# A change to a kernel

A Trainium2 kernel in raw Bass. Each change is traced through the code before it is run; then its result is given, and at the end why.

## The inputs

From the reference program:

~~~python
kernel_name = 'mk_hybrid_d1_jaxref_r8_65fd55'
~~~

The reference program's inputs, by name, type and shape:

~~~text
L0_attn_a_x: float32 [4, 1024, 128]
L0_attn_a_conv_w: float32 [128, 1, 4]
L0_attn_a_conv_b: float32 [128]
L0_attn_a_qk_w: float32 [256, 128]
L0_attn_a_v_w: float32 [256, 128]
L0_attn_a_g_w: float32 [256, 128]
L0_attn_a_g_b: float32 [256]
L0_attn_a_o_w: float32 [128, 256]
L0_attn_a_ln_g: float32 [128]
L0_attn_a_ln_b: float32 [128]
L0_attn_a_freqs: float32 [16, 16]
L0_attn_a_gamma: float32 [16, 1, 1]
L0_attn_b_Wq: float32 [128, 128]
L0_attn_b_Wk: float32 [128, 128]
L0_attn_b_Wv: float32 [128, 128]
L0_attn_b_Wo: float32 [128, 128]
L0_ffn_wqkv: float32 [2, 128, 1536]
L0_ffn_q_scale: float32 [2, 64]
L0_ffn_k_scale: float32 [2, 64]
L0_ffn_wo: float32 [2, 512, 128]
L0_ffn_ln_g: float32 [2, 128]
L0_ffn_ln_b: float32 [2, 128]
L0_ffn_w1: float32 [2, 128, 682]
L0_ffn_b1: float32 [2, 682]
L0_ffn_w2: float32 [2, 341, 128]
L0_ffn_b2: float32 [2, 128]
~~~

## The kernel

This version passes the check below. Parts that the changes do not touch are left out, as marked.

~~~python
import math
from contextlib import ExitStack
import concourse.bass as bass
from concourse import mybir
P = 128
NB, T = 4, 1024
NT = T // P
# ... lines 8 to 13 stand in the diff
AX_X = mybir.AxisListType.X
DEPTH = 2
NH, DH = 8, 64
INNER = NH * DH
NPAIR = NH // 2
WIN = 64
WK = P + WIN
HID_DIM = P * 4 * 2 // 3
NHC = 3
HC = -(-HID_DIM // NHC)
# ... lines 24 to 28 left out
CT = 2
TABLES = 1 + 10 * CT + 1
# ... lines 31 to 38 stand in the diff
MAX_SPLIT = 4
TURN_SLOT = 5
class Count:
    def __init__(self, sem, per, credit=0):
        self.sem, self.per, self.credit = sem, per, credit
    def at(self, g, k):
        return g * self.per + (self.credit + k)
def allocators(nc, ctx, prefix):
    def sb(name, shape, dt=F32):
        return ctx.enter_context(nc.sbuf_tensor(prefix + name, shape, dt))
    def ps(name, shape, dt=F32):
        return ctx.enter_context(nc.psum_tensor(prefix + name, shape, dt))
    def sem(name):
        return nc.alloc_semaphore(prefix + name)
    return sb, ps, sem
class Norm:
    def __init__(self, sem, keep, chunks, banks, dst, rs, sq):
        self.keep, self.chunks, self.banks = keep, chunks, banks
        self.dst, self.rs, self.sq = dst, rs, sq
# ... lines 58 to 105 left out
def ffn_stage(nc, d, keep, stage):
    X, ident, identb = keep["X"], keep["ident"], keep["identb"]
    with nc.cleanup_on_exit(), ExitStack() as ctx:
        sb, ps, sem = allocators(nc, ctx, f"ffn{stage}_")
# ... lines 110 to 116 left out
        COLS = sb("COLS", [P, DEPTH, 3])
        QS = sb("QS", [P, DEPTH, 2, DH])
# ... lines 119 to 127 left out
        QK = sb("QK", [P, 2, 2, NPAIR, P])
# ... lines 129 to 132 left out
        NM = sb("NM", [P, 2, 2, NPAIR])
        DEN = sb("DEN", [P, 2, 2, NPAIR])
        RDEN = sb("RDEN", [P, 2, 2, NPAIR])
        PB = sb("PB", [P, 2, 2, NPAIR, P])
        PT = sb("PT", [P, 2, NPAIR, P])
        OT = sb("OT", [P, 2, NPAIR, NB, P])
        H2, SQ2, RS, HN = (sb(name, [P, NB * P]) for name in ("H2", "SQ2", "RS", "HN"))
        G = sb("G", [HC, NHC, NB * P])
        AG = sb("AG", [HC, NHC, NB * P])
        w0_ps, w1_ps, s_ps, m_ps = (ps(n, [P, 2, 512]) for n in ("w0", "w1", "s", "m"))
        nsq, nrs = [SQ2, H2], [RS, HN]
        s_set, s_qkv, s_qkv1, s_mlp_w, s_wo, s_w2, s_bias, s_folded, s_w1, s_rope, s_rope1, s_scaled, s_zero = (
# ... lines 145 to 153 left out
        scores, negmax, probs, rden, normed = (
            sem(n) for n in ("scores", "negmax", "probs", "rden", "normed"))
# ... lines 156 to 740 left out
def attn_a_stage(nc, d, keep):
    X, ident = keep["X"], keep["ident"]
    with nc.cleanup_on_exit(), ExitStack() as ctx:
        sb, ps, sem = allocators(nc, ctx, "attn_a_")
        XIN = sb("XIN", [P, NB, T])
        XN = sb("XN", [P, NB, PAD + T])
# ... lines 747 to 762 left out
        OUT = sb("OUT", [P, 2, CT, T])
# ... lines 764 to 767 left out
        XC = XIN
# ... lines 769 to 771 left out
        s_gamma, s_pos, s_ident, s_shared, s_w = (sem(n) for n in ("gamma", "pos", "ident", "shared", "w"))
        s_x = [sem(f"x{b}") for b in range(NB)]
        s_set, s_gp, s_tab, s_turns, s_trig, s_sin = (sem(n) for n in ("set", "gp", "tab", "turns", "trig", "sin"))
# ... lines 775 to 1071 left out
        def _(dve):
# ... lines 1073 to 1160 left out
            for w in WINDOWS:
                if w < NU:
# ... lines 1163 to 1172 left out
                    dve.tensor_tensor(A[:, :], cos[:, c, :], Q[:, PAD - 1:PAD - 1 + T], ALU.add).then_inc(kcos, 1)
# ... lines 1174 to 1185 left out
                if w < NU:
                    dve.wait_ge(avg, n + 1)
                    dve.wait_ge(s_ratio, c + 1)
                    dve.tensor_tensor_scan(M[:, :], rdecay[:, c, :], A[:, :], 0.0, ALU.mult, ALU.add).then_inc(summed, 1)
# ... lines 1190 to 1196 left out
def wait(eng, sem, value):
    if not isinstance(value, int) or value > 0:
        eng.wait_ge(sem, value)
def attn_b_stage(nc, d, keep):
    X = keep["X"]
    with nc.cleanup_on_exit(), ExitStack() as ctx:
        sb, ps, sem = allocators(nc, ctx, "attn_b_")
        XN = sb("XN", [P, NB, T])
        XE = sb("XE", [P, T])
# ... lines 1206 to 1231 stand in the diff
        NCH = NB * T // 512
        s_wq, s_wk, s_w, s_set, vq_set = sem("wq"), sem("wk"), sem("w"), sem("set"), sem("vq_set")
        n_centred, n_squared, n_var, n_ln, n_rstd, n_out = (sem("n_centred"), sem("n_squared"), sem("n_var"), sem("n_ln"),
# ... lines 1235 to 1241 stand in the diff
        s_load = [sem(f"load{i}") for i in range(RING)]
        s_rows = [sem(f"rows{i}") for i in range(2)]
        s_back = [[sem(f"back{half}_{i}") for i in range(2)] for half in range(2)]
        s1_mm, s1_read, maxima, parts = sem("s1_mm"), sem("s1_read"), sem("maxima"), sem("parts")
        s2_mm, probs, pv, vq = sem("s2_mm"), sem("probs"), sem("pv"), sem("vq")
# ... lines 1247 to 1282 stand in the diff
                if n == final_step(b):
# ... lines 1284 to 1293 stand in the diff
            return TA[:, w, :], TB[:, w, :]
        def rows_of(n, g):
# ... lines 1296 to 1303 stand in the diff
            for w, (s, names) in enumerate(((s_wq, ("WqT", "WqpT")), (s_wk, ("WkT", "WkpT")))):
                for i in range(2):
# ... lines 1306 to 1342 stand in the diff
                if b >= 2:
                    sp.wait_ge(s1_mm, s1_at["out", b - 2, half] + 1)
# ... lines 1345 to 1347 left out
                cols = slice(half * 512, (half + 1) * 512)
                for g in range(BG):
                    sp.dma_start(DA[rows_of(n, g), b % 2, cols], OS[32 * g + BD:32 * g + 2 * BD, n % 2, cols])\
                      .then_inc(s_back[half][n % 2], 16)
                if (n, half) != (NG - 1, 1):
                    for g in range(BG):
                        sp.dma_start(OA[rows_of(n, g), b % 2, cols], OS[32 * g:32 * g + BD, n % 2, cols])\
# ... lines 1355 to 1362 stand in the diff
            for w in range(2):
                store_parts(0, w)
            for m in range(1, RING):
# ... lines 1366 to 1369 left out
            for n in range(NG):
# ... lines 1371 to 1379 left out
                if n + RING < NG:
                    sp.wait_ge(s2_mm, last_exp(n, NT - 1) + 1)
# ... lines 1382 to 1388 left out
        def _(pe):
# ... lines 1390 to 1414 left out
            def value_product(b):
# ... lines 1416 to 1418 left out
                for t in range(NT):
                    last = pe.matmul(o_ps[t // 4][:, t % 4 * P:(t % 4 + 1) * P], XN[:, b, t * P:(t + 1) * P], Wv[:, :],
                                     start=True, stop=True)
                last.then_inc(v_mm, 1)
# ... lines 1423 to 1448 left out
            for c in range(4, 8):
                w, h = divmod(c - 4, 2)
                if c >= 6:
                    centre(c)
                for i in range(2):
# ... lines 1454 to 1505 stand in the diff
                if (n, j) == (0, 0):
                    pe.wait_ge(v_copied, 2 * NB)
# ... lines 1508 to 1517 stand in the diff
                                     stop=(j == 4 * half + 3), skip_group_check=True)
                last.then_inc(pv, 1)
            def output_unit(b, half):
                k = s1_at["out", b, half]
                wait(pe, s1_read, k - 1)
                pe.wait_ge(s_scaled, 2 * b + half + 1)
                pe.matmul(s1_ps[k % 2][:, :], Wo[:, :], OA[:, b % 2, half * 512:(half + 1) * 512],
                          start=True, stop=True).then_inc(s1_mm, 1)
            FIRST = first_units() - NT
            def step(n, first):
                for slot in range(NT):
                    m = max_group(n, slot)
# ... lines 1530 to 1561 stand in the diff
                                    projection_piece(k)
                        for half in halves:
# ... lines 1564 to 1569 left out
            first = 0
            for n in range(-2, NG + 1):
                first = step(n, first)
        @block.scalar
        def _(act):
            act.preload_act_table_set("natural_log_exp_and_others")
            def square(c):
# ... lines 1577 to 1579 left out
                act.activation(n_sq[:, c % 2, :], s1_ps[c % 2][:, :], ACT.Square).then_inc(n_squared, 1)
            def rstd(c):
# ... lines 1582 to 1584 left out
                act.activation(n_rs[:, c % 2, :], o_ps[c % 2][:, :], ACT.Ln, bias=keep["eps"][:, :]).then_inc(n_ln, 1)
                act.wait_ge(n_ln, c + 1)
                act.activation(n_rs[:, c % 2, :], n_rs[:, c % 2, :], ACT.Exp, scale=-0.5).then_inc(n_rstd, 1)
            def first_part(b, w):
                act.wait_ge(rsum, 2 * b + w + 1)
# ... lines 1590 to 1604 stand in the diff
            def copy_values(b):
                act.wait_ge(v_mm, b + 1)
# ... lines 1607 to 1616 left out
            for c in range(2, 4):
                square(c)
# ... lines 1619 to 1626 stand in the diff
                if c >= 6:
                    square(c)
                rstd(c)
            first_part(1, 0)
            copy_values(0)
# ... lines 1632 to 1639 stand in the diff
                hold(3, w)
            copy_values(3)
            act.wait_ge(n_out, NCH)
            def inverse(b, half):
                cols = slice(half * 512, (half + 1) * 512)
                for i in range(2):
                    act.wait_ge(s_back[half][i], 32 * BG * (2 * b + 2))
                act.activation(DA[:, b % 2, cols], DA[:, b % 2, cols], ACT.Ln).then_inc(s_lden, 1)
                act.wait_ge(s_lden, 2 * b + half + 1)
                act.activation(DA[:, b % 2, cols], DA[:, b % 2, cols], ACT.Exp, scale=-1.0).then_inc(s_rden, 1)
            def copy_out(n, half):
                act.wait_ge(pv, pv_at[n, 4 * half + 3, half] + 1)
                if n >= 2:
# ... lines 1653 to 1690 stand in the diff
            act.wait_ge(s1_mm, s1_at["out", NB - 3, 1] + 1)
            for g in range(BG):
                act.dma_start(OA[rows_of(NG - 1, g), (NB - 1) % 2, 512:], OS[32 * g:32 * g + BD, (NG - 1) % 2, 512:])\
                   .then_inc(s_back[1][(NG - 1) % 2], 16)
            for half in range(2):
# ... lines 1696 to 1709 stand in the diff
                dve.wait_ge((s_wq, s_wk)[w], 16 * 4)
                for i in range(2):
                    for h in range(2):
                        turn(0, w, i, h)
# ... lines 1714 to 1726 stand in the diff
                turn_and_add(w)
            remainder(0)
# ... lines 1729 to 1756 stand in the diff
                if m >= 2:
                    dve.wait_ge(s_rows[m % 2], 16 * (m // 2))
                dve.tensor_copy(MT[:, m % 2, :], s1_ps[k % 2][0:PARTS * BG * NT, 0:P]).then_inc(s1_read, 1)
            def scale(b, half):
                cols = slice(half * 512, (half + 1) * 512)
# ... lines 1762 to 1764 left out
            def output_unit(b, half):
                k = s1_at["out", b, half]
                dve.wait_ge(s1_mm, k + 1)
                x = X[:, b * T + half * 512:b * T + (half + 1) * 512]
                dve.tensor_tensor(x, s1_ps[k % 2][:, :], x, ALU.add).then_inc(s1_read, 1)
            for n in range(-2, NG + 1):
# ... lines 1771 to 1783 stand in the diff
                        if slot in (5, 6):
                            scale(b, slot - 5)
                if n == NG:
# ... lines 1787 to 1791 left out
                            output_unit(b, half)
# ... lines 1793 to 1799 stand in the diff
            pool.wait_ge(s_set, SETS)
            def add(b, w, a, c):
                pool.tensor_tensor(a, a, c, ALU.add).then_inc(rsum, 1)
            def turn_and_add(b, w):
                k = 4 * (b - 2) + 2 * w
                a, c = work_buffers(b, w)
                for i, at in enumerate((a, c)):
                    pool.wait_ge(held, k + i + 1)
                    pool.tensor_tensor(at, at, rope[:, 2 * w + i, :], ALU.mult).then_inc(rotated, 1)
# ... lines 1809 to 1827 stand in the diff
                    pool.wait_ge(pv, pv_at[m - 2, NT - 1, 1] + 1)
                pool.tensor_copy(VQ[:, m % 2, :, :, 0:BD].rearrange("p h t e -> p t h e"), VB[:, m, :, :, :])\
                    .then_inc(vq, 1)
            def offsets(m):
                i = m % 2
# ... lines 1833 to 1847 stand in the diff
            parts_of(1)
            turn_and_add(2, 0)
            values(0)
            def select_future(n, j):
                pool.wait_ge(probs, last_exp(n, j) + 1)
                at = PT[:, j % 2, :, 0:P]
# ... lines 1854 to 1875 left out
def output_stage(nc, out, keep):
    X, ident = keep["X"], keep["ident"]
    with nc.cleanup_on_exit(), ExitStack() as ctx:
        sb, ps, sem = allocators(nc, ctx, "out_")
        O = sb("O", [P, NB * NT, P])
        bank = [ps(f"bank{i}", [P, 512]) for i in range(4)]
# ... lines 1882 to 1885 left out
        def _(pe):
            for n in range(N):
                if n >= 4:
                    pe.wait_ge(s_copied, n - 3)
                for i in range(4):
                    at = (4 * n + i) * P
                    last = pe.transpose(bank[n % 4][:, i * P:(i + 1) * P], X[:, at:at + P], ident[:, :])
                last.then_inc(s_turned, 1)
        @block.vector
        def _(dve):
# ... lines 1896 to 1900 left out
        def _(sp):
# ... lines 1902 to 1907 left out
def network(nc, d, out):
    part = lambda name: {k[len(name) + 1:]: v for k, v in d.items() if k.startswith(name + "_")}
    shared = part("shared")
    with ExitStack() as ctx:
        sb = lambda name, shape, dt=F32: ctx.enter_context(nc.sbuf_tensor(name, shape, dt))
        keep = {"X": sb("X", [P, NB * T]), "ident": sb("ident", [P, P]), "identb": sb("identb", [P, P], BF16),
                "mean": sb("mean", [P, P]), "centre": sb("centre", [P, P]), "eps": sb("eps", [P, 1])}
        attn_a_stage(nc, {**shared, **part("attn_a")}, keep)
        ffn_stage(nc, {**shared, **part("ffn")}, keep, 0)
        attn_b_stage(nc, {**shared, **part("attn_b")}, keep)
# ... lines 1918 to 1925 stand in the diff
    m = np.full((2, WIN, 2, 2, WIN), -1e30)
# ... lines 1927 to 1933 left out
    half = np.arange(0, DH, 2, dtype=np.float32)
# ... lines 1935 to 1953 left out
def kernel(**inputs):
# ... lines 1955 to 1958 left out
    a = {name[len("L0_"):]: np.ascontiguousarray(value) for name, value in inputs.items()}
# ... lines 1960 to 1966 stand in the diff
        "shared_identb": np.eye(P, dtype=np.float32).astype(bf16),
        "shared_mean": np.full((P, P), 1.0 / P, np.float32),
        "shared_centre": (np.eye(P) - 1.0 / P).astype(np.float32),
        "shared_eps": np.full((P, 1), EPS, np.float32),
# ... lines 1971 to 1985 left out
        "ffn_band": band_masks(np).astype(bf16),
# ... lines 1987 to 1993 stand in the diff
        "attn_b_WkpT": a["attn_b_Wk"][pairs][by_row].T,
# ... lines 1995 to 1997 left out
    chunked = lambda v: np.concatenate([v, np.zeros(v.shape[:-1] + (NHC * HC - HID_DIM,), v.dtype)], -1)\
# ... lines 1999 to 2010 left out
    for name, value in arrays.items():
        feeds[f"in_{name}_dram"] = np.ascontiguousarray(value)
        d[name] = nc.dram_tensor(f"in_{name}_dram", value.shape, mybir.dt.from_np(value.dtype),
                                 kind="ExternalInput").ap()
# ... lines 2015 to 2017 left out
~~~

## The check

Each version is built for the chip and then run in the instruction-level simulator with its race detector on. The run must end, and the outputs must be finite and agree with the reference within bounds. A version can fail by a data race, a semaphore race, a deadlock, NaN or inf, wrong values, a read of memory that it has not written, or a refusal by the build. The simulator fills memory that was never written with NaN and refuses most reads of bytes that still belong to an earlier tile.

## Change 1, to the kernel above

~~~diff
--- before.py
+++ after.py
@@ -8,6 +8,7 @@
 PAD = 4
 EPS = 1e-5
 F32 = mybir.dt.float32
+F32R = mybir.dt.float32r
 BF16 = mybir.dt.bfloat16
 ALU = mybir.AluOpType
 ACT = mybir.ActivationFunctionType
@@ -31,8 +32,10 @@
 BH, BD = 16, 8
 BG = 4
 NG = NB * BH // BG
-PARTS = 3
-KS9 = PARTS * PARTS * BD
+PARTS = 2
+TERMS = PARTS * PARTS * BD
+NPAR, NPR = 2, 2
+HROWS = P // NPAR
 VCOLS = 32
 RING = 3
 MAX_TILES = (4, 7, 6, 5, 3, 2, 1, 0)
@@ -1206,26 +1209,24 @@
         W = sb("W", [P, 4, P])
         Wv, Wo = sb("Wv", [P, P]), sb("Wo", [P, P])
         rope = sb("rope", [P, 4, T])
-        causal = sb("causal", [P, 2, P], BF16)
+        causal = sb("causal", [P, 2, 2, P + HROWS], BF16)
         TA, TB = sb("TA", [P, 2, T]), sb("TB", [P, 2, T])
-        RP = sb("RP", [P, 2, PARTS, T], BF16)
+        RP = sb("RP", [P, 2, PARTS, T], F32R)
         VB = sb("VB", [P, NG, NT, BG, BD])
         VQ = sb("VQ", [P, 2, BG, NT, VCOLS])
-        QS = sb("QS", [KS9 + PARTS, RING, BG, T], BF16)
-        KS = sb("KS", [KS9 + PARTS, RING, BG, T], BF16)
-        NX = sb("NX", [P, 2, 2, BG, NT])
-        NM = sb("NM", [P, 2, BG * NT])
-        NP = sb("NP", [P, 2, PARTS, BG * NT], BF16)
-        NR = sb("NR", [P, 2, BG * NT])
-        zeros = sb("zeros", [P, BG * NT])
-        MT = sb("MT", [PARTS * BG * NT, 2, P], BF16)
+        QS = sb("QS", [P, RING, NPR, T], F32R)
+        KS = sb("KS", [P, RING, NPR, T], F32R)
+        NX = sb("NX", [P, 2, 3, NPAR, NPR, 4])
+        NP = sb("NP", [P, 2, PARTS, NPAR * NPR, 2, 4], F32R)
+        zeros = sb("zeros", [P, BG, 4])
+        MT = sb("MT", [PARTS * BG * NT, 2, P])
         PT = sb("PT", [P, 2, BG, T])
         OS = sb("OS", [P, 2, T])
         OA, DA = rope[:, 0:2, :], rope[:, 2:4, :]
         s1_ps = [ps(f"s1_{i}", [P, 512]) for i in range(2)]
         o_ps = [ps(f"o_{i}", [P, 512]) for i in range(2)]
         s2_ps = [ps(f"s2_{i}", [P, 1024]) for i in range(2)]
-        qk_dram = nc.dram_tensor("attn_b_qk_parts", (2, PARTS, NB * P, T), BF16, kind="Internal").ap()
+        qk_dram = nc.dram_tensor("attn_b_qk_parts", (2, PARTS, NB * P, T), F32, kind="Internal").ap()
         n_sq = PT[:, 0, 0, :].rearrange("p (a t) -> p a t", a=2)
         n_rs = PT[:, 0, 1, :].rearrange("p (a t) -> p a t", a=2)
         xn_half = half_columns(XN)
@@ -1235,7 +1236,7 @@
                                                             sem("n_rstd"), sem("n_out"))
         ab_mm, v_mm, v_copied = sem("ab_mm"), sem("v_mm"), sem("v_copied")
         turned, held, rotated = sem("turned"), sem("held"), sem("rotated")
-        rsum, p1, r1, p2, p3 = sem("rsum"), sem("p1"), sem("r1"), sem("p2"), sem("p3")
+        rsum, upper, lower = sem("rsum"), sem("upper"), sem("lower")
         s_parts_out = [sem("q_out"), sem("k_out")]
         s_first_rows = sem("first_rows")
         FIRST_ROWS = BG * BD
@@ -1247,36 +1248,47 @@
         o_read = [sem("o_read0"), sem("o_read1")]
         s_lden, s_rden, s_scaled, s_masked = sem("lden"), sem("rden"), sem("scaled"), sem("masked")
         SELECTS = 3
-        SETS, LOADS, WLOADS = 3, 2 * PARTS, 3 + RING
+        SETS, LOADS, ROWS, WLOADS = 2 + 2 * NPAR, 2 * NPAR * PARTS, NPAR * PARTS, 3
         PIECES = 9
-        def max_heads(i, c):
-            pack = BG if (i, c) in ((0, 0), (4, 1)) else 2 if (i, c) in ((1, 0), (5, 1)) else 1
-            return [(g, pack) for g in range(0, BG, pack)]
         def max_group(n, slot):
             m = n + 1 if slot < MAX_SPLIT else n + 2
             return m if 0 <= m < NG else None
         def max_units(slot):
             i = MAX_TILES[slot]
-            return [(i, c, g, pack) for c in range(i // 4 + 1) for g, pack in max_heads(i, c)]
-        def exp_heads(j):
-            pack = 1 if j < 4 else 2 if j < 6 else BG
-            return [(g, pack) for g in range(0, BG, pack)]
+            if i == 0:
+                return [(par, P, [(0, 0, pr) for pr in range(NPR)] + [(4, 1, pr) for pr in range(NPR)])
+                        for par in range(NPAR)]
+            units = []
+            for c in range(1 if i <= 4 else 2):
+                packed = (i, c) in ((1, 0), (5, 1))
+                width = min(512, (i + 1) * P - c * 512)
+                for group in ([range(NPR)] if packed else [[pr] for pr in range(NPR)]):
+                    units += [(par, width, [(i, c, pr) for pr in group]) for par in range(NPAR)]
+            return units
+        def exp_units(j):
+            units = []
+            for half in range(j // 4, 2):
+                n = NPR if piece(j, half)[1] - piece(j, half)[0] <= 256 else 1
+                units += [(half, pr, n) for pr in range(0, NPR, n)]
+            return units
+        def piece(j, half):
+            return max(j * P, half * 512), (half + 1) * 512
         def final_step(b):
             return min(4 * b + 5, NG)
         s1_at, s2_at, pv_at = {}, {}, {}
         for n in range(-2, NG + 1):
             for slot in range(NT):
                 m = max_group(n, slot)
-                units = [] if m is None else max_units(slot)
-                for i, c, g, pack in units[:1]:
-                    s1_at[m, i, c, g] = len(s1_at)
+                units = range(0 if m is None else len(max_units(slot)))
+                for u in units[:1]:
+                    s1_at[m, slot, u] = len(s1_at)
                 if slot == TURN_SLOT and 0 <= n + 1 < NG:
                     s1_at["turn", n + 1] = len(s1_at)
-                for i, c, g, pack in units[1:]:
-                    s1_at[m, i, c, g] = len(s1_at)
+                for u in units[1:]:
+                    s1_at[m, slot, u] = len(s1_at)
                 if 0 <= n < NG:
-                    for g, pack in exp_heads(slot):
-                        s2_at[n, slot, g] = len(s2_at)
+                    for u in range(len(exp_units(slot))):
+                        s2_at[n, slot, u] = len(s2_at)
                     for half in range(slot // 4, 2):
                         pv_at[n, slot, half] = len(pv_at)
             for b in range(NB):
@@ -1284,10 +1296,10 @@
                     for half in range(2):
                         s1_at["out", b, half] = len(s1_at)
         def last_max(m):
-            i, c, g, pack = max_units(MAX_SPLIT - 1)[-1]
-            return s1_at[m, i, c, g]
-        def last_exp(n, j):
-            return s2_at[n, j, exp_heads(j)[-1][0]]
+            slot = MAX_SPLIT - 1
+            return s1_at[m, slot, len(max_units(slot)) - 1]
+        def last_exp(n, j, half=1):
+            return max(s2_at[n, j, u] for u, unit in enumerate(exp_units(j)) if unit[0] <= half)
         def work_buffers(b, w):
             if b == 2:
                 return ((XN[:, 0, :], XN[:, 1, :]), (XE[:, :], XN[:, 2, :]))[w]
@@ -1296,8 +1308,8 @@
             return slice(n % 4 * 32 + g * BD, n % 4 * 32 + (g + 1) * BD)
         def first_units():
             return sum(len(max_units(slot)) for slot in range(NT))
-        def chunk_keys(i, c):
-            return c * 512, min((c + 1) * 512, (i + 1) * P)
+        def rows_for(par, n):
+            return slice(par * HROWS, par * HROWS + n)
         block = ctx.enter_context(nc.Block())
         @block.sync
         def _(sp):
@@ -1306,37 +1318,36 @@
                     sp.dma_start(W[:, 2 * w + i, :], d[names[i]]).then_inc(s, 16)
                     sp.dma_start(rope[:, 2 * w + i, :], d["rope"][:, 2 * w + i, :]).then_inc(s, 16)
             sp.dma_start(Wv[:, :], d["WvT"]).then_inc(s_w, 16)
-            sp.dma_start(causal[:, :, :], d["causal"]).then_inc(s_w, 16)
+            sp.dma_start(causal[:, :, :, :], d["causal"]).then_inc(s_w, 16)
             sp.dma_start(Wo[:, :], d["WoT"]).then_inc(s_w, 16)
-            for k in range(RING):
-                sp.dma_start(KS[KS9:KS9 + PARTS, k, :, :], d["ones"].unsqueeze(1).broadcast_to([PARTS, BG, T]))\
-                  .then_inc(s_w, 16)
             def store_parts(b, w):
-                sp.wait_ge(p3, 2 * b + w + 1)
+                sp.wait_ge(lower, 2 * b + w + 1)
                 lo = 0 if b else FIRST_ROWS
-                sp.dma_start(qk_dram[w][:, b * P + lo:(b + 1) * P, :].rearrange("a c t -> c a t"), RP[lo:P, w, :, :])\
-                  .then_inc(s_parts_out[w], 16)
+                sp.dma_start(qk_dram[w][:, b * P + lo:(b + 1) * P, :].rearrange("a c t -> c a t"),
+                             RP[lo:P, w, :, :].bitcast(F32)).then_inc(s_parts_out[w], 16)
             def store_first_rows(w):
-                sp.wait_ge(p3, w + 1)
-                sp.dma_start(qk_dram[w][:, 0:FIRST_ROWS, :].rearrange("a c t -> c a t"), RP[0:FIRST_ROWS, w, :, :])\
-                  .then_inc(s_first_rows, 16)
+                sp.wait_ge(lower, w + 1)
+                sp.dma_start(qk_dram[w][:, 0:FIRST_ROWS, :].rearrange("a c t -> c a t"),
+                             RP[0:FIRST_ROWS, w, :, :].bitcast(F32)).then_inc(s_first_rows, 16)
             def load(m):
-                rows = slice(m * BG * BD, (m + 1) * BG * BD)
                 if m:
                     sp.wait_ge(s_parts_out[0], 16 * (m // 4 + 1))
                 else:
                     sp.wait_ge(s_first_rows, 16 * 2)
-                for a in range(PARTS):
-                    at = slice(a * PARTS * BD, (a + 1) * PARTS * BD)
-                    q = qk_dram[0][a, rows, :].rearrange("(e g) t -> e (g t)", g=BG).unsqueeze(1)\
-                        .broadcast_to([BD, PARTS, BG * T])
-                    sp.dma_start(QS[at, m % RING, :, :].rearrange("p g t -> p (g t)"), q).then_inc(s_load[m % RING], 16)
-                if m:
-                    sp.wait_ge(s_parts_out[1], 16 * (m // 4 + 1))
-                for a in range(PARTS):
-                    at = slice(a * PARTS * BD, (a + 1) * PARTS * BD)
-                    k = qk_dram[1][:, rows, :].rearrange("c (e g) t -> e c (g t)", g=BG)
-                    sp.dma_start(KS[at, m % RING, :, :].rearrange("p g t -> p (g t)"), k).then_inc(s_load[m % RING], 16)
+                for w, dst in enumerate((QS, KS)):
+                    if m and w:
+                        sp.wait_ge(s_parts_out[1], 16 * (m // 4 + 1))
+                    for par in range(NPAR):
+                        lo = (m * NPAR + par) * BD * NPR
+                        for a in range(PARTS):
+                            at = par * HROWS + a * PARTS * BD
+                            if w:
+                                src = qk_dram[1][:, lo:lo + BD * NPR, :].rearrange("c (e q) t -> e c (q t)", q=NPR)
+                            else:
+                                src = qk_dram[0][a, lo:lo + BD * NPR, :].rearrange("(e q) t -> e (q t)", q=NPR)\
+                                    .unsqueeze(1).broadcast_to([BD, PARTS, NPR * T])
+                            sp.dma_start(dst[at:at + PARTS * BD, m % RING, :, :].rearrange("p q t -> p (q t)").bitcast(F32),
+                                         src).then_inc(s_load[m % RING], 16)
             def store_out(n, half):
                 b = n // 4
                 sp.wait_ge(o_read[half], n + 1)
@@ -1355,8 +1366,12 @@
                           .then_inc(s_back[half][n % 2], 16)
             def rows(m):
                 sp.wait_ge(s1_read, s1_at["turn", m] + 1)
-                sp.dma_start(QS[KS9:KS9 + PARTS, m % RING, :, :].rearrange("a g t -> a (g t)"), MT[:, m % 2, :])\
-                  .then_inc(s_rows[m % 2], 16)
+                for par in range(NPAR):
+                    for a in range(PARTS):
+                        at = par * HROWS + TERMS + 1 + a
+                        of = (a * NPAR + par) * NPR * NT
+                        sp.dma_start(QS[at:at + 1, m % RING, :, :].rearrange("a q t -> a (q t)").bitcast(F32),
+                                     MT[of:of + NPR * NT, m % 2, :]).then_inc(s_rows[m % 2], 16)
             for w in range(2):
                 store_first_rows(w)
             load(0)
@@ -1454,52 +1469,60 @@
                     product(1, w, i, h)
                 mean(c)
             pe.wait_ge(n_out, NCH)
-            def max_unit(m, i, c, g, pack):
-                k = s1_at[m, i, c, g]
-                lo, hi = chunk_keys(i, c)
-                width = hi - lo
+            def mask(at, par, kind, half, n, first):
+                rows = rows_for(par, HROWS)
+                pe.matmul(at, causal[rows, kind, half, 0:P],
+                          causal[rows, kind, half:half + 1, P:P + HROWS].broadcast_to([HROWS, n, HROWS]), start=first,
+                          stop=True, skip_group_check=True)
+            def max_unit(m, slot, u):
+                k = s1_at[m, slot, u]
+                par, width, segments = max_units(slot)[u]
                 bank = s1_ps[k % 2]
+                n = len(segments)
                 wait(pe, s1_read, k - 1)
-                diagonal = hi == (i + 1) * P
+                i, c, _ = segments[0]
+                diagonal = c * 512 + width == (i + 1) * P
                 if diagonal:
-                    at = bank[:, 0:pack * width].rearrange("p (q w) -> p q w", q=pack)[:, :, width - P:width]
-                    pe.matmul(at, keep["identb"][:, :], causal[:, 0:1, :].broadcast_to([P, pack, P]), start=True,
-                              stop=True)
-                for q in range(pack):
-                    last = pe.matmul(bank[:, q * width:(q + 1) * width], QS[0:KS9, m % RING, g + q, i * P:(i + 1) * P],
-                                     KS[0:KS9, m % RING, g + q, lo:hi], start=not diagonal, stop=True,
+                    at = bank[:, 0:n * width].rearrange("p (q w) -> p q w", q=n)
+                    for half in range(2):
+                        lo = width - P + half * HROWS
+                        mask(at[:, :, lo:lo + HROWS], par, 0, half, n, half == 0)
+                rows = rows_for(par, TERMS + 1)
+                for q, (i, c, pr) in enumerate(segments):
+                    last = pe.matmul(bank[:, q * width:(q + 1) * width], QS[rows, m % RING, pr, i * P:(i + 1) * P],
+                                     KS[rows, m % RING, pr, c * 512:c * 512 + width], start=not diagonal, stop=True,
                                      skip_group_check=True)
                 last.then_inc(s1_mm, 1)
             def turn_unit(m):
                 k = s1_at["turn", m]
                 pe.wait_ge(s1_read, k - 1)
-                pe.wait_ge(parts, 4 * (m + 1))
-                pe.matmul(s1_ps[k % 2][0:PARTS * BG * NT, 0:P], NP[:, m % 2, :, :].rearrange("p a i -> p (a i)"),
-                          keep["identb"][:, :], start=True, stop=True).then_inc(s1_mm, 1)
-            def exp_unit(n, j, g, pack):
-                k = s2_at[n, j, g]
-                width = T - j * P
-                pitch = T // pack if j < 7 else P
-                bank = s2_ps[k % 2]
+                pe.wait_ge(parts, PARTS * (m + 1))
+                pe.matmul(s1_ps[k % 2][0:PARTS * BG * NT, 0:P],
+                          NP[:, m % 2, :, :, :, :].rearrange("p a g h i -> p (a g h i)").bitcast(F32),
+                          keep["ident"][:, :], start=True, stop=True).then_inc(s1_mm, 1)
+            def exp_unit(n, j, u):
+                k = s2_at[n, j, u]
+                half, first, pack = exp_units(j)[u]
+                lo, hi = piece(j, half)
+                width = hi - lo
                 wait(pe, probs, k - 1)
-                if (n, j, g) == (0, 0, 0):
+                if (n, j, u) == (0, 0, 0):
                     pe.wait_ge(held, 4 * (NB - 2))
-                if (j, g) == (0, 0):
-                    pe.wait_ge(s_rows[n % 2], 16 * (n // 2 + 1))
-                each = max(1, 512 // pitch)
-                selected = n >= SELECTS
-                for q in range(0, 0 if selected else pack, each):
-                    at = bank[:, q * pitch:q * pitch + each * min(pitch, 512)]\
-                        .rearrange("p (q w) -> p q w", q=each)[:, :, 0:P]
-                    pe.matmul(at, keep["identb"][:, :], causal[:, 1:2, :].broadcast_to([P, each, P]), start=True,
-                              stop=True)
+                if (j, u) == (0, 0):
+                    pe.wait_ge(s_rows[n % 2], 16 * ROWS * (n // 2 + 1))
+                bank = [s2_ps[k % 2][:, par * 512:par * 512 + pack * width] for par in range(NPAR)]
+                masked = n < SELECTS and half == j // 4
+                if masked:
+                    for h in range(2):
+                        for par in range(NPAR):
+                            at = bank[par].rearrange("p (q w) -> p q w", q=pack)[:, :, h * HROWS:(h + 1) * HROWS]
+                            mask(at, par, 1, h, pack, h == 0)
                 for q in range(pack):
-                    for lo in range(0, width, 512):
-                        hi = min(width, lo + 512)
-                        last = pe.matmul(bank[:, q * pitch + lo:q * pitch + hi],
-                                         KS[:, n % RING, g + q, j * P:(j + 1) * P],
-                                         QS[:, n % RING, g + q, j * P + lo:j * P + hi],
-                                         start=(q * pitch + lo) % 512 == 0 if selected else lo > 0, stop=True,
+                    for par in range(NPAR):
+                        rows = rows_for(par, TERMS + 1 + PARTS)
+                        last = pe.matmul(bank[par][:, q * width:(q + 1) * width],
+                                         KS[rows, n % RING, first + q, j * P:(j + 1) * P],
+                                         QS[rows, n % RING, first + q, lo:hi], start=not masked and q == 0, stop=True,
                                          skip_group_check=True)
                 last.then_inc(s2_mm, 1)
             def value_block(n, j, half):
@@ -1508,10 +1531,10 @@
                 if j == 0:
                     wait(pe, o_read[half], n)
                     pe.wait_ge(vq, n + 1)
-                pe.wait_ge(probs, last_exp(n, j) + 1)
+                pe.wait_ge(probs, last_exp(n, j, half) + 1)
                 if n >= SELECTS:
                     pe.wait_ge(s_masked, NT * (n - SELECTS) + j + 1)
-                lo, hi = max(j * P, half * 512), (half + 1) * 512
+                lo, hi = piece(j, half)
                 for g in range(BG):
                     last = pe.matmul(o_ps[half][VCOLS * g:VCOLS * (g + 1), lo - half * 512:512], VQ[:, n % 2, g, j, :],
                                      PT[:, j % 2, g, lo - j * P:hi - j * P], start=(j == 0),
@@ -1530,32 +1553,32 @@
                     scores = [] if m is None else max_units(slot)
                     if m is not None and slot == MAX_SPLIT:
                         pe.wait_ge(s_load[m % RING], 16 * LOADS * (m // RING + 1))
-                    heads = exp_heads(slot) if 0 <= n < NG else []
+                    exps = range(len(exp_units(slot)) if 0 <= n < NG else 0)
                     v, j = (n, slot - 1) if slot else (n - 1, NT - 1)
                     halves = list(range(j // 4, 2)) if 0 <= v < NG else []
-                    pieces, done = len(heads) + len(halves), 0
+                    pieces, done = len(exps) + len(halves), 0
                     def some_maxima(done):
-                        for unit in scores[len(scores) * done // pieces:len(scores) * (done + 1) // pieces]:
-                            max_unit(m, *unit)
+                        for u in range(len(scores) * done // pieces, len(scores) * (done + 1) // pieces):
+                            max_unit(m, slot, u)
                         return done + 1
-                    for k, (g, pack) in enumerate(heads):
-                        exp_unit(n, slot, g, pack)
+                    for u in exps:
+                        exp_unit(n, slot, u)
                         done = some_maxima(done)
-                        if slot == TURN_SLOT and k == 0 and n + 1 < NG:
+                        if slot == TURN_SLOT and u == 0 and n + 1 < NG:
                             turn_unit(n + 1)
-                        if len(halves) == 2 and k == len(heads) // 2 - 1:
+                        if len(halves) == 2 and u == len(exps) // 2 - 1:
                             value_block(v, j, halves[0])
                             done = some_maxima(done)
-                        if halves and k == len(heads) - 1:
+                        if halves and u == len(exps) - 1:
                             value_block(v, j, halves[-1])
                             done = some_maxima(done)
-                    if not heads:
-                        for unit in scores[:1]:
-                            max_unit(m, *unit)
+                    if not exps:
+                        for u in range(len(scores))[:1]:
+                            max_unit(m, slot, u)
                         if slot == TURN_SLOT and n == -1:
                             turn_unit(0)
-                        for unit in scores[1:]:
-                            max_unit(m, *unit)
+                        for u in range(len(scores))[1:]:
+                            max_unit(m, slot, u)
                             if m == 0:
                                 before, first = first, first + 1
                                 for k in range((2 * PIECES + 2) * before // FIRST, (2 * PIECES + 2) * first // FIRST):
@@ -1590,15 +1613,12 @@
                 wait(act, s_parts_out[w], 16 * b)
                 if b == 1:
                     act.wait_ge(s_first_rows, 16 * 2)
-                act.activation(RP[:, w, 0, :], work_buffers(b, w)[0], ACT.Copy).then_inc(p1, 1)
-            def second_part(b, w):
-                act.wait_ge(r1, 2 * b + w + 1)
-                act.activation(RP[:, w, 1, :], work_buffers(b, w)[0], ACT.Copy).then_inc(p2, 1)
+                act.activation(RP[:, w, 0, :], work_buffers(b, w)[0], ACT.Copy).then_inc(upper, 1)
             def hold(b, w):
                 if b == 2:
                     act.wait_ge(v_mm, 2 + w)
                 else:
-                    act.wait_ge(p3, 2 + w + 1)
+                    act.wait_ge(lower, 2 + w + 1)
                 for i in range(2):
                     act.wait_ge(ab_mm, 8 * b + 4 * w + 2 * i + 2)
                     act.activation(work_buffers(b, w)[i], s2_ps[i][:, :], ACT.Copy).then_inc(held, 1)
@@ -1619,8 +1639,6 @@
             rstd(2)
             rstd(3)
             first_part(0, 1)
-            for w in range(2):
-                second_part(0, w)
             for c in range(4, 6):
                 square(c)
             for c in range(4, 8):
@@ -1632,8 +1650,6 @@
             first_part(1, 1)
             copy_values(1)
             hold(2, 0)
-            for w in range(2):
-                second_part(1, w)
             hold(2, 1)
             copy_values(2)
             for w in range(2):
@@ -1653,38 +1669,36 @@
                     act.wait_ge(s_back[half][n % 2], 32 * BG * (n // 2))
                 act.activation(OS[:, n % 2, half * 512:(half + 1) * 512], o_ps[half][:, :], ACT.Copy)\
                    .then_inc(o_read[half], 1)
-            def exp_unit(n, j, g, pack):
-                k = s2_at[n, j, g]
-                width = T - j * P
-                pitch = T // pack if j < 7 else P
+            def exp_unit(n, j, u):
+                k = s2_at[n, j, u]
+                half, first, pack = exp_units(j)[u]
+                lo, hi = piece(j, half)
+                width = hi - lo
                 act.wait_ge(s2_mm, k + 1)
-                if g == 0 and (n, j) >= (0, 2):
+                if u == 0 and (n, j) >= (0, 2):
                     v, i = (n, j - 2) if j >= 2 else (n - 1, j + 6)
                     act.wait_ge(pv, pv_at[v, i, 1] + 1)
-                act.activation(PT[:, j % 2, g:g + pack, 0:width],
-                               s2_ps[k % 2][:, 0:pack * pitch].rearrange("p (q w) -> p q w", q=pack)[:, :, 0:width],
-                               ACT.Exp).then_inc(probs, 1)
+                bank = s2_ps[k % 2][:, :].rearrange("p (r x) -> p r x", r=NPAR)[:, :, 0:pack * width]
+                out = PT[:, j % 2, NPAR * first:NPAR * (first + pack), lo - j * P:hi - j * P]
+                if pack > 1:
+                    bank = bank.rearrange("p r (q w) -> p r q w", q=pack)
+                    out = out.rearrange("p (q r) w -> p r q w", r=NPAR)
+                act.activation(out, bank, ACT.Exp).then_inc(probs, 1)
             for n in range(NG):
                 for j in range(NT):
-                    for g, pack in exp_heads(j):
-                        exp_unit(n, j, g, pack)
-                        if (j, g) == (1, 0) and n >= 1:
+                    for u in range(len(exp_units(j))):
+                        exp_unit(n, j, u)
+                        if (j, u) == (1, 0) and n >= 1:
                             copy_out(n - 1, 1)
-                        if (n, j, g) == (0, 1, 1):
+                        if (n, j, u) == (0, 1, 1):
                             for w in range(2):
                                 first_part(2, w)
-                        if (n, j, g) == (0, 6, 0):
-                            for w in range(2):
-                                second_part(2, w)
-                        if (n, j, g) == (1, 5, 0):
+                        if (n, j, u) == (1, 5, 0):
                             for w in range(2):
                                 first_part(3, w)
-                        if (n, j, g) == (1, 7, 0):
-                            for w in range(2):
-                                second_part(3, w)
-                        if n % 4 == 1 and n > 1 and j in (2, 3) and g == 0:
+                        if n % 4 == 1 and n > 1 and j in (2, 3) and u == 0:
                             inverse(n // 4 - 1, j - 2)
-                        if (j, g) == (5, 0):
+                        if (j, u) == (5, 0):
                             copy_out(n, 0)
             copy_out(NG - 1, 1)
             act.wait_ge(o_read[1], NG)
@@ -1696,14 +1710,13 @@
                 inverse(NB - 1, half)
         @block.vector
         def _(dve):
-            dve.memset(NX[:, :, 1, :, 0:4], 3e38).then_inc(s_set, 1)
             def normed(c):
                 dve.wait_ge(n_rstd, c + 1)
                 dve.tensor_tensor(xn_half(c), s1_ps[c % 2][:, :], n_rs[:, c % 2, :], ALU.mult).then_inc(n_out, 1)
             def turn(b, w, i, h):
                 half = slice(h * 512, (h + 1) * 512)
                 dve.wait_ge(ab_mm, 8 * b + 4 * w + (2 * h + i if b else 2 * i + h) + 1)
-                wait(dve, p3, (w + 1) * b)
+                wait(dve, lower, (w + 1) * b)
                 dve.tensor_tensor((TA, TB)[i][:, w, half], s2_ps[i][:, half], rope[:, 2 * w + i, half], ALU.mult)\
                    .then_inc(turned, 1)
             def turn_and_add(w):
@@ -1714,13 +1727,10 @@
                 dve.wait_ge(turned, 4 * w + 4)
                 dve.tensor_tensor(TA[:, w, :], TA[:, w, :], TB[:, w, :], ALU.add).then_inc(rsum, 1)
             def remainder(w):
-                dve.wait_ge(p1, w + 1)
+                dve.wait_ge(upper, w + 1)
                 dve.wait_ge(rsum, w + 1)
-                dve.tensor_tensor(TA[:, w, :], TA[:, w, :], RP[:, w, 0, :], ALU.subtract).then_inc(r1, 1)
-            def third_part(w):
-                dve.wait_ge(p2, w + 1)
-                dve.wait_ge(r1, w + 1)
-                dve.tensor_tensor(RP[:, w, 2, :], TA[:, w, :], RP[:, w, 1, :], ALU.subtract).then_inc(p3, 1)
+                dve.tensor_tensor(RP[:, w, 1, :], TA[:, w, :], RP[:, w, 0, :].bitcast(F32), ALU.subtract)\
+                   .then_inc(lower, 1)
             for c in range(2):
                 normed(c)
             for w in range(2):
@@ -1729,28 +1739,32 @@
             for c in range(2, 4):
                 normed(c)
             remainder(1)
-            for w in range(2):
-                third_part(w)
             for c in range(4, NCH):
                 w, h = divmod(c - 4, 2)
                 for i in range(2):
                     turn(1, w, i, h)
                 normed(c)
             dve.wait_ge(s_set, SETS)
-            def max_unit(m, i, c, g, pack):
-                k = s1_at[m, i, c, g]
-                lo, hi = chunk_keys(i, c)
+            def max_unit(m, slot, u):
+                k = s1_at[m, slot, u]
+                par, width, segments = max_units(slot)[u]
+                n = len(segments)
+                i, c, pr = segments[0]
                 dve.wait_ge(s1_mm, k + 1)
-                dve.tensor_reduce(NX[:, m % 2, c, g:g + pack, i],
-                                  s1_ps[k % 2][:, 0:pack * (hi - lo)].rearrange("p (q w) -> p q w", q=pack),
-                                  AX_X, ALU.max, negate=True).then_inc(s1_read, 1)
+                if m >= 2 and (slot, u) == (MAX_SPLIT, 0):
+                    dve.wait_ge(parts, PARTS * (m - 1))
+                bank = s1_ps[k % 2][:, 0:n * width]
+                if i == 0:
+                    at, bank = NX[:, m % 2, 0:3:2, par, :, 0], bank.rearrange("p (c q w) -> p c q w", c=2, q=NPR)
+                else:
+                    at = NX[:, m % 2, 2 if c else i // 4, par, pr:pr + n, i % 4]
+                    bank = bank.rearrange("p (q w) -> p q w", q=n)
+                dve.tensor_reduce(at, bank, AX_X, ALU.max, negate=True).then_inc(s1_read, 1)
             def maximum(m):
                 i = m % 2
                 dve.wait_ge(s1_read, last_max(m) + 1)
-                if m >= 2:
-                    dve.wait_ge(parts, 4 * (m - 1))
-                nx = lambda c: NX[:, i, c, :, :].rearrange("p g t -> p (g t)")
-                dve.tensor_tensor(NM[:, i, :], nx(0), nx(1), ALU.min).then_inc(maxima, 1)
+                nx = lambda c: NX[:, i, c, :, :, :].rearrange("p r q t -> p (r q t)")
+                dve.tensor_tensor(nx(1), nx(1), nx(2), ALU.min).then_inc(maxima, 1)
             def turn_unit(m):
                 k = s1_at["turn", m]
                 dve.wait_ge(s1_mm, k + 1)
@@ -1771,13 +1785,13 @@
                 closing = [b for b in range(NB - 1) if n == final_step(b)]
                 for slot in range(NT):
                     m = max_group(n, slot)
-                    scores = [] if m is None else max_units(slot)
-                    for unit in scores[:1]:
-                        max_unit(m, *unit)
+                    scores = range(0 if m is None else len(max_units(slot)))
+                    for u in scores[:1]:
+                        max_unit(m, slot, u)
                     if slot == TURN_SLOT and 0 <= n + 1 < NG:
                         turn_unit(n + 1)
-                    for unit in scores[1:]:
-                        max_unit(m, *unit)
+                    for u in scores[1:]:
+                        max_unit(m, slot, u)
                     if m is not None and slot == MAX_SPLIT - 1:
                         maximum(m)
                     for b in closing:
@@ -1793,7 +1807,14 @@
             dve.wait_ge(s1_read, len(s1_at))
         @block.gpsimd
         def _(pool):
-            pool.memset(zeros[:, :], 0.0).then_inc(s_set, 1)
+            pool.memset(zeros[:, :, :], 0.0).then_inc(s_set, 1)
+            for par in range(NPAR):
+                at = par * HROWS + TERMS
+                pool.wait_ge(s_set, 2 * par + 1)
+                pool.memset(KS[at:at + 1 + PARTS, :, :, :].bitcast(F32), 1.0).then_inc(s_set, 1)
+                pool.wait_ge(s_set, 2 * par + 2)
+                pool.memset(QS[at:at + 1, :, :, :].bitcast(F32), 0.0).then_inc(s_set, 1)
+            pool.wait_ge(s_set, SETS - 1)
             pool.memset(VQ[:, :, :, :, :], 0.0).then_inc(vq_set, 1)
             pool.wait_ge(vq_set, 1)
             pool.memset(VQ[:, :, :, :, BD:2 * BD], 1.0).then_inc(s_set, 1)
@@ -1809,19 +1830,13 @@
                 pool.wait_ge(rotated, k + 2)
                 add(b, w, a, c)
             def remainder(b, w):
-                at = work_buffers(b, w)[0]
-                pool.wait_ge(p1, 2 * b + w + 1)
+                pool.wait_ge(upper, 2 * b + w + 1)
                 pool.wait_ge(rsum, 2 * b + w + 1)
-                pool.tensor_tensor(at, at, RP[:, w, 0, :], ALU.subtract).then_inc(r1, 1)
-            def third_part(b, w):
-                pool.wait_ge(p2, 2 * b + w + 1)
-                pool.wait_ge(r1, 2 * b + w + 1)
-                pool.tensor_tensor(RP[:, w, 2, :], work_buffers(b, w)[0], RP[:, w, 1, :], ALU.subtract).then_inc(p3, 1)
+                pool.tensor_tensor(RP[:, w, 1, :], work_buffers(b, w)[0], RP[:, w, 0, :].bitcast(F32), ALU.subtract)\
+                    .then_inc(lower, 1)
             def parts_of(b):
                 for w in range(2):
                     remainder(b, w)
-                for w in range(2):
-                    third_part(b, w)
             def values(m):
                 pool.wait_ge(v_copied, 2 * (m // 4 + 1))
                 if m >= 2:
@@ -1833,15 +1848,12 @@
                 pool.wait_ge(maxima, m + 1)
                 if m >= 2:
                     pool.wait_ge(s1_mm, s1_at["turn", m - 2] + 1)
-                nm, nr = NM[:, i, :], NR[:, i, :]
-                part = lambda a: NP[:, i, a, :]
-                pool.tensor_tensor(part(0), nm, zeros[:, :], ALU.add).then_inc(parts, 1)
-                pool.wait_ge(parts, 4 * m + 1)
-                pool.tensor_tensor(nr, nm, part(0), ALU.subtract).then_inc(parts, 1)
-                pool.wait_ge(parts, 4 * m + 2)
-                pool.tensor_tensor(part(1), nr, zeros[:, :], ALU.add).then_inc(parts, 1)
-                pool.wait_ge(parts, 4 * m + 3)
-                pool.tensor_tensor(part(2), nr, part(1), ALU.subtract).then_inc(parts, 1)
+                nm = NX[:, i, 0:2, :, :, :].rearrange("p h r q t -> p h (r q) t")
+                part = lambda a: NP[:, i, a, :, :, :].rearrange("p g h t -> p h g t")
+                pool.tensor_tensor(part(0), nm, zeros[:, :, :].unsqueeze(1).broadcast_to([P, 2, BG, 4]), ALU.add)\
+                    .then_inc(parts, 1)
+                pool.wait_ge(parts, PARTS * m + 1)
+                pool.tensor_tensor(part(1), nm, part(0).bitcast(F32), ALU.subtract).then_inc(parts, 1)
             for w in range(2):
                 pool.wait_ge(turned, 8 + 4 * w + 4)
                 add(1, w, *work_buffers(1, w))
@@ -1918,8 +1930,23 @@
         ffn_stage(nc, {**shared, **part("ffn")}, keep, 1)
         output_stage(nc, out, keep)
 def causal_masks(np):
-    low = np.tril(np.ones((P, P), bool))
-    return np.where(np.stack([low, low.T], 1), 0.0, -3e38)
+    r = np.arange(HROWS)[:, None]
+    c = np.arange(HROWS)[None, :]
+    m = np.zeros((HROWS, 2, 2, P + HROWS))
+    low, high, cut = m[..., 0:HROWS], m[..., HROWS:P], m[..., P:]
+    low[:, 0, 0] = r == c
+    cut[:, 0, 0] = -3e38 * (c > r)
+    high[:-1, 0, 1] = (r == c)[:-1]
+    low[-1, 0, 1] = 1.0
+    cut[:, 0, 1] = -3e38 * (c > r)
+    cut[-1, 0, 1] = -3e38
+    low[1:, 1, 0] = (r == c)[1:]
+    high[0, 1, 0] = 1.0
+    cut[:, 1, 0] = -3e38 * (c < r)
+    cut[0, 1, 0] = -3e38
+    high[:, 1, 1] = r == c
+    cut[:, 1, 1] = -3e38 * (c < r)
+    return np.concatenate([m, m], 0)
 def band_masks(np):
     q = np.arange(WIN)[:, None]
     c = np.arange(WIN)[None, :]
@@ -1960,7 +1987,7 @@
     tiles = lambda v: v.reshape(CT, P).T
     column = lambda v: v.reshape(P, 1)
     pairs = np.arange(P) ^ 1
-    by_row = np.arange(P).reshape(NG // NB, BG, BD).transpose(0, 2, 1).reshape(P)
+    by_row = np.arange(P).reshape(NG // NB, NPR, NPAR, BD).transpose(0, 2, 3, 1).reshape(P)
     bf16 = ml_dtypes.bfloat16
     arrays = {
         "shared_ident": np.eye(P, dtype=np.float32),
@@ -1987,7 +2014,6 @@
         "ffn_rope": xpos_tables(np),
         "attn_b_causal": causal_masks(np).astype(bf16),
         "attn_b_rope": rope_tables(np)[by_row],
-        "attn_b_ones": np.ones((PARTS, T), np.float32).astype(bf16),
         "attn_b_WqT": a["attn_b_Wq"][by_row].T,
         "attn_b_WqpT": a["attn_b_Wq"][pairs][by_row].T,
         "attn_b_WkT": a["attn_b_Wk"][by_row].T,
~~~

### Trace

1. Hunks in order.
- `F32R` is added. `PARTS` becomes 2, `TERMS` = 32, `NPAR` = `NPR` = 2 and `HROWS` = 64.
- Buffers: `causal` [P,2,2,192]; `RP`, `QS`, `KS`, `NP` become F32R; `NX` gets three planes; `NM` and `NR` go; `MT` is fp32.
- Semaphores: `p1, r1, p2, p3` become `upper, lower`. `SETS` = 6, `LOADS` = 8, `ROWS` = 4, `WLOADS` = 3.
- Unit tables `max_units`, `exp_units` and `piece` are rewritten.
- SP: loads per (w, par, a), and four row DMAs per group.
- PE: half masks, 33-row max products, 35-row exp products, fp32 turn.
- ACT: `second_part` goes and the exp layout changes. DVE: the `NX` memset goes and `maximum` is in place. Pool: memsets of `KS` and `QS` constant rows, two-part offsets.
- Host: `causal_masks` and `by_row` change.

2. Space, bytes per partition. `X` 16384, other keeps about 1800, `XN` 16384, `XE` 4096, `W` 2048, `Wv`/`Wo` 1024, `rope` 16384, `TA`/`TB` 16384, `VB` 16384, `VQ` 8192, `PT` 32768, `OS` 8192, `QS`+`KS` 49152, `RP` 16384, `causal` 1536, `NX` 384, `NP` 512, `zeros` 64, `MT` 1024. The sum is about 209,100 against about 208 KiB usable. It fits.

3. Are the masks right? For kind 0, half 0, query q<64 picks row q of `cut`, which is -3e38 for c>q; queries above 63 get zero. For half 1, queries 0..63 pick row 63 (all -3e38), queries 64..126 pick their own row, and 127 picks none. Kind 1 mirrors this. -3e38 is finite in bf16, and each output element receives at most one such term.

4. PSUM bits. `mask(..., half == 0)` starts the bank once. The second mask finds clear bits and overwrites, and the scores then add or overwrite. Unmasked exp uses `start=not masked and q == 0`; q=1 takes disjoint columns with clear bits. Packed max cases (1,0), (5,1), (0,0) and (4,1) are all diagonal: 256=256, 512+256=768, 128=128, 512+128=640. The two parities read different row halves, but exp gives each its own bank (`par * 512`). Max units on one bank are separated by `wait(pe, s1_read, k - 1)`. The PSUM rule about different row tiles in one bank is respected.

5. Layout. `by_row` orders (group, par, e, pr), and `lo = (m * NPAR + par) * BD * NPR` matches. `QS` row a*16+e*2+c meets `KS` row a*16+e*2+c. The exp output "p (q r) w" puts head 2*pr+par at `PT`, which is the natural head order for `VQ`. Turn rows are (a, par, pr, tile), equal to `of`. These agree.

6. `NX` planes. Tile 0 writes planes 0 and 2 through `0:3:2` for (0,0) and (4,1); tiles 4 to 7 with c=0 write plane 1. `maximum` takes the min of planes 1 and 2, so the removed 3e38 fill is unneeded. Reuse at m=2 waits `parts` ≥ 2, which is offsets(0) complete.

7. Unit order. Slot 5 has 4 max units and 2 exps + 1 half = 3 pieces, so the first call covers range(0, 1) and then the turn follows, as in `s1_at`. Slot 2 has 3 exps, so value half 0 falls at u=0. Slot 4 has 2 exps and also u=0. Slot 7 has one exp and one half. DVE walks the same order.

8. `MT` reuse still waits `16 * (m // 2)`, although four DMAs now add 64 per group. At m=2 the wait for 16 proves little. DVE first waits `s1_mm` for turn 2, though, and PE issued that after exp (0,0,0), whose `pe.wait_ge(s_rows[n % 2], 16 * ROWS * (n // 2 + 1))` demanded 64. The older row DMAs are finished, so the stale constant is harmless.

9. DMA dtypes. A float32r destination would count as a casting DMA, which the Trainium skill (DMA: Bandwidth & Descriptors) allows only on GpSimd. Every SP copy of an `F32R` tensor bitcasts to `F32` on the SBUF side against fp32 DRAM or `MT`, so none of these casts. Load counts: 2·2·2 = 8 = `LOADS`; three weight DMAs = `WLOADS`.

10. Parts on ACT, DVE and Pool. Removing `second_part` leaves `upper` → remainder → `lower`. `store_parts` waits `lower`; `first_part(b)` waits `s_parts_out`; `hold(3, w)` waits `lower` ≥ 3+w, which is the remainder of (1,w). Pool reaches it after ACT's first_part(1, w), with no cycle.

11. Constant rows. Pool counts `s_set`: zeros 1, KS 2, QS 3, KS 4, QS 5, VQ 6, matching `SETS`. Who orders the first PE read of rows 32 and 96? Max unit k=0 (n=-2, slot 4, m=0, par 0) reads `QS[rows, ...]` and `KS[rows, ...]` with `rows_for(par, TERMS + 1)`, partitions 0..32. Unit k=1 reads 64..96. Rows 32 and 96 are written only by Pool's memsets.

12. PE waits before those reads. `wait(pe, s1_read, k - 1)` is -1 and 0, so nothing is emitted. `pe.wait_ge(n_out, NCH)` is met by DVE's `normed`, all issued before `dve.wait_ge(s_set, SETS)`. `s_load[0]` comes from SP `load(0)`, gated on `s_first_rows`, hence on `lower` 1 and 2. Those come from DVE's `remainder` for b=0, which depends on ACT `upper` and DVE `rsum`. None passes through Pool.

13. Another link? Pool's first increment after its own `s_set` wait that another engine consumes is `rsum` from `add(1, w, ...)`, read by ACT's `first_part(1, 0)`. That sits after ACT's last `rstd`, so `n_out` does not depend on it. `v_copied` would carry it, but its printed PE wait is at value block (0,0), and projection pieces run only inside the `scores[1:]` loop, after `max_unit`. From k=2 on, `s1_read` ≥ 1 comes from DVE after `SETS`. Only k=0 and k=1 are uncovered.

14. Some PE lines are left out (1390 to 1414, 1423 to 1448). The old kernel had only `NX`, `zeros` and `VQ` behind `s_set`, and PE reads of `VQ` go through `vq`; its ones rows were counted in `s_w`. The diff takes them out of `s_w` and adds no PE wait on `s_set`. The printed lines leave the pair unordered, with Pool likely finished long before in time.

15. Weighing. Arithmetic, layout, counts and space hold, and the `s_rows` constant is covered. The one open fault is the pair Pool memset of row 32 or 96 against the first two max products. The values would probably be right, but a race detector that follows semaphores should report it. The forecast is a data race, with doubt from the unprinted PE start.

Verdict before the run: it fails with a data race (chance of passing: 42 in 100).

### Result

The version failed with a data race.

~~~text
RaceCondition: Single-core race (core 0)
READ(attn_b_KS) without proper synchronization with prior op WRITE(attn_b_KS) which is Pool instruction #219, but this READ is only synchronized with Pool instructions through #217.
Prior Instruction I-18979 :  PL Memset wait:S[attn_b_set]>=1 out=[dt.float32@attn_b_KS_set+196608:[[6144, 3], [1, 6144]]] mode=Const constant=1065353216  update:S[attn_b_set]++1
Current Instruction I-11854 :  PE Matmult out=[dt.float32@attn_b_s1_0_set:[[512, 128], [1, 512]]] in=[dt.float32r@attn_b_KS_set:[[6144, 33], [1, 512]], dt.float32r@attn_b_QS_set+384:[[6144, 33], [1, 128]]] start_tensor_calc=False stop_tensor_calc=True tile_size=(64, 128) tile_position=(0, 0)  update:S[attn_b_s1_mm]++1
~~~

## Trying a fix

Steps 10 to 15 hold; step 13 names the pair: Pool's #219 sets `KS` row 32 (196608 = 32·6144), and PE's 33-row product at `QS`+384 is unit k=0. PE needs `s_set` before both parities. Step 8's `16 * (m // 2)` is a stale count, mended too.

~~~diff
--- before.py
+++ after.py
@@ -1470,4 +1470,5 @@
                 mean(c)
             pe.wait_ge(n_out, NCH)
+            pe.wait_ge(s_set, SETS)
             def mask(at, par, kind, half, n, first):
                 rows = rows_for(par, HROWS)
@@ -1770,5 +1771,5 @@
                 dve.wait_ge(s1_mm, k + 1)
                 if m >= 2:
-                    dve.wait_ge(s_rows[m % 2], 16 * (m // 2))
+                    dve.wait_ge(s_rows[m % 2], 16 * ROWS * (m // 2))
                 dve.tensor_copy(MT[:, m % 2, :], s1_ps[k % 2][0:PARTS * BG * NT, 0:P]).then_inc(s1_read, 1)
             def scale(b, half):
~~~

`s_set` reaches 6 only after all four constant-row memsets, so PE's wait covers every ring slot and both parities. Pool sets them before any wait on another engine, so no cycle forms. The `s_rows` wait now counts all four DMAs per earlier group, which need nothing from the waiting copy. The remaining risk is a second race or a value fault that the first stop hid. Chance of passing: 80 in 100.

The patched version passed the check.

The pass confirms that PE lacked an order with Pool's memsets; the patched version was not run on a chip. The first hunk is a cure. Count 6 also orders PE after the `VQ` memsets, where 5 covers the constant rows. The `s_rows` hunk was not tested alone and is not proven needed, since PE's wait for 64 already covered it. `dve.wait_ge(s_set, SETS)` stays, though DVE's maxima follow `s1_mm`.

## Why change 1 failed

The rule is that every engine which reads an operand that another engine's compute wrote needs its own path of waits, or a barrier, back to the writer. The Trainium skill (Trainium Architecture — The Big Picture) says that engines run independently and that unsynced access is a real hazard. Before the change, max products read only `0:KS9`, and the ones rows were DMA loads counted in `WLOADS`. The waits give a chip no order here either; whether a chip would read stale bytes was not tested.

The trace in hindsight. Steps 11 to 13 decided it, and they hold: row 32 has a Pool writer, and k=0 has no wait that passes through that memset. The recounts hold: `s_set` reaches 6, the SBUF sum is 209,092 bytes (the other keeps are 1,796), and `LOADS` is 8. Step 14 rested on left-out PE lines; the result settles that none of them orders the reported read. Step 8's argument that PE's wait for 64 covers `16 * (m // 2)` holds by the printed lines; the patched version raises that count all the same. The likely pairs at row 96 and in `QS` are not named by the message, and the same PE wait covers them.

To carry over. When constant operand rows move from a counted DMA to another engine's memset, or a matmul's partition range grows to include them, check that a path of waits leads from the reading engine's first product back to that memset, either directly or through another engine. Ring waits such as `s1_read` are still empty at that point.
